# A change to a kernel

A Trainium2 kernel in raw Bass. Each change is traced through the code before it is run; then its result is given, and at the end why.

## The inputs

The reference program's inputs, by name, type and shape:

~~~text
L0_attn_hidden_states: float32 [16, 256, 128]
L0_attn_Wq: float32 [128, 128]
L0_attn_bq: float32 [128]
L0_attn_Wk: float32 [128, 128]
L0_attn_bk: float32 [128]
L0_attn_Wv: float32 [128, 128]
L0_attn_bv: float32 [128]
L0_attn_Wfq: float32 [128, 128]
L0_attn_bfq: float32 [128]
L0_attn_Wfk: float32 [128, 128]
L0_attn_bfk: float32 [128]
L0_ffn_norm_scale: float32 [128]
L0_ffn_gate_w: float32 [32, 128]
L0_ffn_gate_b: float32 [32]
L0_ffn_w1: float32 [32, 256, 128]
L0_ffn_b1: float32 [32, 256]
L0_ffn_w2: float32 [32, 128, 128]
L0_ffn_b2: float32 [32, 128]
~~~

## The kernel

This version passes the check below. Parts that the changes do not touch are left out, as marked.

~~~python
from contextlib import ExitStack
import concourse.bass as bass
from concourse import mybir
P = 128
H = 128
NTOK = 4096
NTILE = NTOK // P
NCHUNK = 2
CT = NTILE // NCHUNK
NE = 32
TOPK = 4
PAIRS = CT * TOPK
GT = 4
EW = 3 * H
ST = -(-(CT * TOPK + NE - 1) // (2 * GT)) * 2 * GT
NG = ST // GT
GW = GT * H
SLOTS = ST * P
NB = CT // 2
NHEAD = 16
HD = H // NHEAD
EPS = 1e-5
LIMIT = 7.0
NPHASE = 2 * NCHUNK
NRG = CT // GT
CG = 4
NCG = CT // CG
KVW = H + NHEAD
NGF = NCHUNK * NG
COMB0 = NGF - CT + 2
STORE_LAG = 5
ALU = mybir.AluOpType
ACT = mybir.ActivationFunctionType
F32 = mybir.dt.float32
BF16 = mybir.dt.bfloat16
I32 = mybir.dt.int32
U32 = mybir.dt.uint32
X_AXIS = mybir.AxisListType.X
def sweep(eng, lead, n, tail, body, cut=None, late=None):
    for k in range(lead):
        body(k, k % 2, k // 2)
    for first, stop, run in ((lead, cut or n, body), (cut or n, n, late)):
        if first < stop:
            with eng.Fori(0, (stop - first) // 2) as i:
                for r in range(2):
                    run(i * 2 + (first + r), r, i + first // 2)
    for k in range(n, n + tail):
        (late or body)(k, k % 2, k // 2)
def live(k, lag, n):
    return not isinstance(k, int) or 0 <= k - lag < n
def wait_count(eng, sem, count):
    if not isinstance(count, int) or count > 0:
        eng.wait_ge(sem, count)
def build(nc, x, wq, bq, wk, bk, wvT, bv, wfqT, bfq, wfkT, bfk,
          nscale, gwT, gate_b, w12T, b1, b2, out, xs, ys):
    with ExitStack() as ctx:
        def sb(name, shape, dt=F32):
            return ctx.enter_context(nc.sbuf_tensor(name, shape, dt))
        def sem(name):
            return ctx.enter_context(nc.semaphore(name))
        X = sb("X", [P, NTILE * H])
        U = sb("U", [P, NTILE * H])
        W = sb("W", [P, NE * EW])
        YG = sb("YG", [P, PAIRS, H])
# ... lines 65 to 73 left out
        before = sb("before", [P, P], BF16)
# ... lines 75 to 93 left out
        wfk_s = sb("wfk_s", [P, H])
        bqk_s = sb("bqk_s", [P, 2])
        qkvW = sb("qkvW", [P, 3 * H])
        abias_f = sb("abias_f", [96, 3 * H])
        abias_r = sb("abias_r", [96, 3 * H])
        abias_p = sb("abias_p", [96, 3 * H], BF16)
        st = sb("st", [P, CT * 6])
        sum2 = sb("sum2", [P, CT])
        dif = sb("dif", [P, CT])
        var = sb("var", [P, CT])
        vq = sb("vq", [P, 2 * CT])
        rs = sb("rs", [P, 2 * CT])
        nshift = sb("nshift", [P, CT])
# ... lines 107 to 122 left out
        base = sb("base", [P, NE])
# ... lines 124 to 132 left out
        wtop = sb("wtop", [P, NCHUNK * PAIRS])
# ... lines 134 to 136 left out
        esm = swish[:].rearrange("p s (a h) -> p s a h", a=4)
        ssum = sb("ssum", [P, 2, 4])
        vext = sb("vext", [P, 2, 2, H + 2])
        qT = hidT[:, 1].rearrange("p (s n) -> p s n", s=2)
        kvd = sb("kvd", [P, 2, KVW])
        drec = sb("drec", [P, 2, NHEAD])
        ctxs = sb("ctxs", [P, 2, H])
        PS = ctx.enter_context(nc.psum_tensor("PS", [P, 8, 512], F32))
        TP = [PS[:, 0, :], PS[:, 1, :]]
        H1 = [PS[:, 2:4, :].rearrange("p a n -> p (a n)"), PS[:, 4:6, :].rearrange("p a n -> p (a n)")]
        HT = PS[:, 6, :]
        YP = PS[:, 7, :]
        LOG = [PS[:, 2, 0:GT * NE], PS[:, 5, 0:GT * NE]]
        RANK = PS[:, 3, :]
        CNT = PS[0:NE, 4, 0:1]
        SPAN = PS[0:NE, 4, 2:3]
        BASE = PS[:, 4, 4:4 + NE]
        EID = PS[0:1, 4, 64:64 + ST]
        KV = PS[:, 6, 0:H + 2]
        CTX = PS[:, 7, 0:2 * KVW].rearrange("p (a n) -> p a n", a=2)
# ... lines 157 to 159 left out
        attn_loaded = sem("attn_loaded")
        w_loaded = sem("w_loaded")
        zero_ready = sem("zero_ready")
        filled = [sem(f"filled{c}") for c in range(NCHUNK)]
        const_step = sem("const_step")
        chain = sem("chain")
        stats_done = sem("stats_done")
        var_ready = sem("var_ready")
        std_ready = sem("std_ready")
        norm_ready = sem("norm_ready")
        u_done = sem("u_done")
        base_done = sem("base_done")
        uT_done = sem("uT_done")
# ... lines 173 to 201 left out
        gathered = [sem(f"gathered{r}") for r in range(2)]
        combined = sem("combined")
# ... lines 204 to 213 left out
        v_copied = sem("v_copied")
        q_turned = sem("q_turned")
        qT_ready = sem("qT_ready")
        kv_done = sem("kv_done")
        kvd_ready = sem("kvd_ready")
        ctx_done = sem("ctx_done")
        drec_ready = sem("drec_ready")
        ctxs_ready = sem("ctxs_ready")
        srec_ready = sem("srec_ready")
        attn_done = sem("attn_done")
# ... lines 224 to 230 left out
        ZW = PAIRS // 2 * H
        NZ = SLOTS * H // (P * ZW)
        assert NZ * P * ZW == SLOTS * H
        NSMALL, NATTN, NW = 3 + 6, 7 + 3, 1
        NCONST = 18
        block = ctx.enter_context(nc.Block())
        @block.sync
        def _(sp):
            for g in range(NRG):
                t = slice(g * GT, (g + 1) * GT)
                sp.dma_start(X[:, g * GW:(g + 1) * GW].rearrange("p (t h) -> p t h", h=H), x_v[0][:, t])\
                    .then_inc(x_loaded[g], 16)
            sp.dma_start(scale_col[:], nscale).then_inc(small_loaded, 16)
            sp.dma_start(gw[:], gwT).then_inc(small_loaded, 16)
            sp.dma_start(gb[:], gate_b.partition_broadcast(P)).then_inc(small_loaded, 16)
            for r in range(3):
                sp.dma_start(bias_f[NE * r:NE * r + NE, 0:2 * H], b1).then_inc(small_loaded, 16)
                sp.dma_start(bias_f[NE * r:NE * r + NE, 2 * H:3 * H], b2).then_inc(small_loaded, 16)
            sp.wait_ge(zero_ready, 1)
            for c in range(NCHUNK):
                for z in range(NZ):
                    sp.dma_start(xs[c].rearrange("(z p a) h -> z p (a h)", z=NZ, p=P)[z], zero)\
                        .then_inc(filled[c], 16)
                if c == 0:
                    for d in range(1, NCHUNK):
                        sp.dma_start(X[:, d * CT * H:(d + 1) * CT * H].rearrange("p (t h) -> p t h", h=H),
                                     x_v[d]).then_inc(x_rest_loaded, 16)
                    sp.dma_start(W[:], w12T).then_inc(w_loaded, 16)
            sp.wait_ge(bias_ready, 1)
            for q in range(3):
                sp.dma_start(bias3[q:q + 1, :].rearrange("o (e n) -> o e n", n=EW), bias_p[NE * q:NE * q + NE, :])\
                    .then_inc(bias3_loaded, 16)
            def experts(f):
                def load(c, k, r):
                    wait_count(sp, x_turned, k + (f * NGF + c * NG - 1))
                    sp.dma_start(xrow[:, r, :], xs_v[c][bass.ds(k, 1)].rearrange("g p n -> (g p) n"))\
                        .then_inc(xrow_loaded[r], 16)
                def store(c, k, r):
                    sp.wait_ge(yrow_ready, k + (f * NGF + c * NG + 1))
                    sp.dma_start(ys_v[c][bass.ds(k, 1)].rearrange("g p n -> (g p) n"), yrow[:, r, :])\
                        .then_inc(yrow_stored[r], 16)
                lead = STORE_LAG + 1
                for c in range(NCHUNK):
                    sp.wait_ge(scattered[c], 16 * PAIRS * (f + 1))
                    for k in range(lead):
                        load(c, k, k % 2)
                        if k >= STORE_LAG:
                            store(c, k - STORE_LAG, (k - STORE_LAG) % 2)
                        elif c:
                            store(c - 1, NG + k - STORE_LAG, (k - STORE_LAG) % 2)
                    with sp.Fori(0, (NG - lead) // 2) as i:
                        for r in range(2):
                            load(c, i * 2 + (lead + r), r)
                            store(c, i * 2 + (lead + r - STORE_LAG), (r + STORE_LAG) % 2)
                for k in range(NG - STORE_LAG, NG):
                    store(NCHUNK - 1, k, k % 2)
            for f in range(2):
                experts(f)
            for c in range(NCHUNK):
                for g in range(NCG):
                    sp.wait_ge(combined, PAIRS * (NCHUNK + c) + CG * TOPK * (g + 1))
                    t = c * CT + g * CG
                    sp.dma_start(out_v[c * NCG + g], X[:, t * H:(t + CG) * H].rearrange("p (t h) -> p t h", h=H))\
                        .then_inc(out_stored, 16)
            sp.wait_ge(out_stored, 16 * NCHUNK * NCG)
        @block.gpsimd
        def _(pool):
            made = [0]
            def step(ins):
                made[0] += 1
                ins.then_inc(const_step, 1)
# ... lines 302 to 331 left out
            assert made[0] == NCONST
            g.memset(YG[:, 0:PAIRS // 2, :], 0.0).then_inc(zero_ready, 1)
            def scatter(ph):
                c = ph % NCHUNK
# ... lines 336 to 348 left out
            def gather(ph):
# ... lines 350 to 355 left out
                for t in range(CT):
                    if ph and t % CG == 0:
                        pool.wait_ge(combined, PAIRS * (ph - 1) + TOPK * (t + CG))
                    wait_count(pool, gathered[t % 2], 16 * TOPK * ((ph * CT + t) // 2))
                    for k in range(TOPK):
                        i = c * PAIRS + t * TOPK + k
                        pool.indirect_dma_start(
                            out=YG[:, t * TOPK + k, :], out_offset=None,
                            in_=ys[c], in_offset=bass.IndirectOffsetOnAxis(ap=row[:, i:i + 1], axis=0),
                        ).then_inc(gathered[t % 2], 16)
            for f in range(2):
                for c in range(NCHUNK):
# ... lines 368 to 371 left out
        def _(act):
            a = nc.scalar
            for dst, src in ((wq_s, wq), (wk_s, wk), (wfq_s, wfqT), (wfk_s, wfkT)):
                act.dma_start(dst[:], src).then_inc(attn_loaded, 16)
            act.dma_start(qkvW[:, 2 * H:3 * H], wvT).then_inc(attn_loaded, 16)
            act.dma_start(bqk_s[:, 0:1], bq).then_inc(attn_loaded, 16)
            act.dma_start(bqk_s[:, 1:2], bk).then_inc(attn_loaded, 16)
            for n, src in enumerate((bfq, bfk, bv)):
                act.dma_start(abias_f[:, n * H:(n + 1) * H], src.partition_broadcast(96)).then_inc(attn_loaded, 16)
            def normalise(n):
                act.wait_ge(var_ready, n + 1)
                a.activation(vq[:], vq[:], ACT.Sqrt).then_inc(std_ready, 1)
            def route(ph, n):
                c = ph % NCHUNK
                normalise(n)
                act.wait_ge(norm_ready, n + 1)
                if ph >= NCHUNK:
                    act.wait_ge(scattered[c], 16 * PAIRS * (ph // NCHUNK))
                def rows(q):
                    for t in range(q * GT, (q + 1) * GT):
                        i = (c * CT + t) * H
                        a.activation(U[:, i:i + H], X[:, i:i + H], ACT.Identity, scale=rs[:, CT + t:CT + t + 1],
                                     bias=nshift[:, t:t + 1]).then_inc(u_done, 1)
                rows(0)
                if ph == 0:
                    act.wait_ge(small_loaded, 16 * NSMALL)
                for q in range(NRG):
                    if q + 1 < NRG:
                        rows(q + 1)
                    Q = ph * NRG + q
                    act.wait_ge(uT_done, Q + 1)
                    wait_count(act, logits_done, Q - 1)
                    a.activation(tT[:, q % 2, :], TP[q % 2], ACT.Copy, scale=scale_col[:, 0:1]).then_inc(tT_done, 1)
                act.wait_ge(dlog_ready, ph + 1)
                a.activation(elog[:], dlog[:], ACT.Exp).then_inc(elog_ready, 1)
            def experts(f):
                g0 = f * NGF
                def step(k, r, m):
                    s = 1 - r
                    if live(k, 0, NGF):
                        act.wait_ge(x_turned, k + (g0 + 1))
                        wait_count(act, h1_done, k + (g0 - 1))
                        a.activation(xT[:, r, :], TP[r], ACT.Copy, scale=scale_col[:, 0:1]).then_inc(xT_ready, 1)
                    if live(k, 3, NGF):
                        act.wait_ge(hid_turned, k + (g0 - 2))
                        wait_count(act, y_done, k + (g0 - 4))
                        a.activation(hidT[:, s, :], HT, ACT.Copy).then_inc(hidT_ready, 1)
                    if live(k, 1, NGF):
                        act.wait_ge(glu_ready, k + g0)
                        wait_count(act, hid_ready, k + (g0 - 2))
                        a.activation(swish[:, s, :], glu[:, s, :], ACT.Gelu_apprx_sigmoid).then_inc(swish_ready, 1)
                sweep(act, 6, NGF, 3, step)
            def attention(c, n):
                n0 = c * NB
                normalise(n)
                act.wait_ge(norm_ready, n + 1)
                def norm_rows(k, s):
                    wait_count(act, a_turned, k + (n0 - 1))
                    for i in range(2):
                        t = k * 2 + i
                        a.activation(arow[:, s, i * H:(i + 1) * H], X[:, bass.ds((t + c * CT) * H, H)], ACT.Identity,
                                     scale=rs[:, bass.ds(t, 1)], bias=nshift[:, bass.ds(t, 1)]).then_inc(arow_ready, 1)
                def step(k, r, m):
                    s = 1 - r
                    if live(k, 0, NB):
                        act.wait_ge(a_turned, k + (n0 + 1))
                        wait_count(act, qkv_done, k + (n0 - 1))
                        a.activation(aT[:, r, :], PS[:, 0, 0:2 * H], ACT.Copy).then_inc(aT_ready, 1)
                    if live(k, -1, NB):
                        norm_rows(k + 1, s)
                    if live(k, 1, NB):
                        act.wait_ge(nmax_ready, k + n0)
                        wait_count(act, kv_done, k + (n0 - 2))
                        for i in range(4):
                            a.activation(esm[:, s, i, :], PS[:, 2 + 2 * s + i // 2, (i % 2) * H:(i % 2 + 1) * H], ACT.Exp,
                                         bias=nmax[:, s, i:i + 1], accum_out=ssum[:, s, i:i + 1]).then_inc(esm_ready, 1)
                    if live(k, 2, NB):
                        act.wait_ge(q_turned, k + (n0 - 1))
                        wait_count(act, ctx_done, k + (n0 - 3))
                        a.activation(qT[:, r, :], PS[:, 1, 0:2 * H], ACT.Copy).then_inc(qT_ready, 1)
                    if live(k, 1, NB):
                        act.wait_ge(srec_ready, k + n0)
                        for i in range(2):
                            a.activation(vext[:, s, i, 0:H], PS[:, 2 + 2 * s + i, 2 * H:3 * H], ACT.Copy,
                                         scale=vext[:, s, i, H:H + 1]).then_inc(v_copied, 1)
                norm_rows(0, 0)
                sweep(act, 4, NB - 2, 5, step)
            for c in range(NCHUNK):
                route(c, c)
# ... lines 461 to 466 left out
        def _(dve):
            v = nc.vector
            linked = [0]
            def link(ins):
                linked[0] += 1
                ins.then_inc(chain, 1)
                dve.wait_ge(chain, linked[0])
            def stats(t, tile):
                v.bn_stats(st[:, bass.ds(tile * 6, 6)], X[:, bass.ds(t * H, H)]).then_inc(stats_done, 1)
            def normalise(n, rows):
                dve.wait_ge(stats_done, CT * (n + 1))
                s6 = st[:].rearrange("p (t s) -> p s t", s=6)
                link(v.tensor_tensor(sum2[:], s6[:, 1, :], s6[:, 4, :], ALU.add))
                link(v.tensor_tensor(dif[:], s6[:, 1, :], s6[:, 4, :], ALU.subtract))
                link(v.tensor_tensor(var[:], s6[:, 2, :], s6[:, 5, :], ALU.add))
                link(v.scalar_tensor_tensor(dif[:], dif[:], 0.25, dif[:], ALU.mult, ALU.mult))
                link(v.scalar_tensor_tensor(var[:], var[:], 1.0 / H, dif[:], ALU.mult, ALU.add))
                link(v.tensor_scalar(vq[:, 0:CT], var[:], EPS, None, ALU.add))
                v.scalar_tensor_tensor(vq[:, CT:2 * CT], vq[:, 0:CT], EPS, var[:], ALU.mult, ALU.add)\
                    .then_inc(var_ready, 1)
                dve.wait_ge(std_ready, n + 1)
                link(v.reciprocal(rs[:], vq[:]))
                v.scalar_tensor_tensor(nshift[:], sum2[:], -0.5, rs[:, rows], ALU.mult, ALU.mult)\
                    .then_inc(norm_ready, 1)
            def route(ph, n):
                c = ph % NCHUNK
                normalise(n, slice(CT, 2 * CT))
                link(v.tensor_scalar(bscale[:], rs[:, 0:CT], 0.5, 1.0, ALU.mult, ALU.add))
                link(v.scalar_tensor_tensor(bshift[:], sum2[:], -0.25, rs[:, 0:CT], ALU.mult, ALU.mult))
                def residual(q):
                    dve.wait_ge(u_done, CT * ph + (q + 1) * GT)
                    for t in range(q * GT, (q + 1) * GT):
                        xt = X[:, (c * CT + t) * H:(c * CT + t + 1) * H]
                        v.tensor_scalar(xt, xt, bscale[:, t:t + 1], bshift[:, t:t + 1],
                                        ALU.mult, ALU.add).then_inc(base_done, 1)
                residual(0)
                residual(1)
                if ph == 0:
                    dve.wait_ge(small_loaded, 16 * NSMALL)
                for q in range(NRG):
                    Q = ph * NRG + q
# ... lines 508 to 535 left out
                v.tensor_tensor(dlog[:].rearrange("p (t k) -> p t k", k=TOPK), t8[:, :, 0:TOPK],
                                t8[:, :, 0:1].broadcast_to(tk), ALU.subtract).then_inc(dlog_ready, 1)
                dve.wait_ge(counted, ph + 1)
                link(v.tensor_copy(counts[:], CNT))
                link(v.tensor_scalar(over[:], steps128[:], counts[:, 0:1], None, ALU.is_lt))
                with nc.allow_low_precision(reason="integers up to 16"):
                    v.tensor_reduce(ntiles[:], over[:], X_AXIS, ALU.add).then_inc(ntiles_ready, 1)
                dve.wait_ge(spans_done, ph + 1)
                v.tensor_copy(base[:], BASE).then_inc(based, 1)
                v.tensor_copy(span[:], SPAN).then_inc(based, 1)
                dve.wait_ge(based, 2 * ph + 2)
                def rows(first, stop):
                    n = stop - first
                    wh = where[:, first * NE:stop * NE].rearrange("p (t e) -> p t e", e=NE)
# ... lines 550 to 566 left out
                rows(0, GT)
                v.tensor_scalar(ended[:], slot_no[:], span[:, 0:1], None, ALU.is_ge).then_inc(ended_ready, 1)
                rows(GT, CT)
                dve.wait_ge(eid_done, ph + 1)
# ... lines 571 to 581 left out
            def split(src, rest, dst):
                link(v.tensor_copy(dst[:], src[:]))
                link(v.tensor_tensor(rest[:], src[:], dst[:], ALU.subtract))
                for q in (1, 2):
                    link(v.tensor_copy(dst[NE * q:NE * q + NE, :], rest[NE * q:NE * q + NE, :]))
                link(v.tensor_tensor(rest[64:96, :], rest[64:96, :], dst[64:96, :], ALU.subtract))
                v.tensor_copy(dst[64:96, :], rest[64:96, :]).then_inc(bias_ready, 1)
            def experts(f):
                g0, ph = f * NGF, f * NCHUNK
                def step(k, r, m, combining=False):
                    s = 1 - r
                    h1 = H1[s].rearrange("p (q g f) -> p g q f", q=GT, g=2)
                    t = k - COMB0
                    adding = combining and live(t, 0, CT)
                    def add(j):
                        if not adding:
                            return
                        if j == 0:
                            dve.wait_ge(gathered[r], (m + (ph * CT - COMB0) // 2 + 1) * (16 * TOPK))
                        else:
                            dve.wait_ge(combined, t * TOPK + (PAIRS * ph + j))
                        xt = X[:, bass.ds(t * H, H)]
                        v.scalar_tensor_tensor(xt, YG[:, bass.ds(t * TOPK + j, 1), :].rearrange("p o h -> p (o h)"),
                                               wtop[:, bass.ds(t * TOPK + j, 1)], xt, ALU.mult, ALU.add)\
                            .then_inc(combined, 1)
                    if live(k, 4, NGF):
                        dve.wait_ge(y_done, k + (g0 - 3))
                        wait_count(dve, yrow_stored[r], (m + (g0 // 2 - 2)) * 16)
                        v.tensor_copy(yrow[:, r, :], YP).then_inc(yrow_ready, 1)
                    add(0)
                    if live(k, 1, NGF):
                        dve.wait_ge(h1_done, k + g0)
                        wait_count(dve, swish_ready, k + (g0 - 2))
                        v.tensor_scalar(glu[:, s, :].rearrange("p (q f) -> p q f", q=GT), h1[:, 0],
                                        LIMIT, None, ALU.min).then_inc(glu_ready, 1)
                    add(1)
                    if live(k, 1, NGF):
                        wait_count(dve, hid_ready, k + (g0 - 2))
                        v.tensor_scalar(lin[:, s, :].rearrange("p (q f) -> p q f", q=GT), h1[:, 1],
                                        -LIMIT, LIMIT, ALU.max, ALU.min).then_inc(lin_ready, 1)
                    add(2)
                    if live(k, 1, NGF):
                        dve.wait_ge(swish_ready, k + g0)
                        dve.wait_ge(lin_ready, k + g0)
                        wait_count(dve, hid_turned, k + (g0 - 2))
                        v.scalar_tensor_tensor(hid[:, s, :], lin[:, s, :], 1.0, swish[:, s, :], ALU.add, ALU.mult)\
                            .then_inc(hid_ready, 1)
                    add(3)
                    if adding and f == 0:
                        dve.wait_ge(combined, t * TOPK + (PAIRS * ph + TOPK))
                        stats(t, t)
                dve.wait_ge(base_done, CT * (ph + 1))
                sweep(dve, 6, NGF, 4, step, COMB0, lambda k, r, m: step(k, r, m, True))
            def combine(ph):
                c = ph % NCHUNK
                dve.wait_ge(base_done, CT * (ph + 1))
                for g in range(NCG):
                    tiles = range(g * CG, g * CG + CG)
                    for r in range(2):
                        dve.wait_ge(gathered[r], 16 * TOPK * ((ph * CT + (g + 1) * CG) // 2))
                    for k in range(TOPK):
                        for t in tiles:
                            if k:
                                dve.wait_ge(combined, PAIRS * ph + CG * TOPK * g + CG * (k - 1) + t % CG + 1)
                            xt = X[:, (c * CT + t) * H:(c * CT + t + 1) * H]
                            w = c * PAIRS + t * TOPK + k
                            v.scalar_tensor_tensor(xt, YG[:, t * TOPK + k, :], wtop[:, w:w + 1], xt,
                                                   ALU.mult, ALU.add).then_inc(combined, 1)
                    if ph < NCHUNK:
                        for t in tiles:
                            dve.wait_ge(combined, PAIRS * ph + CG * TOPK * (g + 1) - CG + t % CG + 1)
                            stats(c * CT + t, t)
            def attention(c, n):
                n0 = c * NB
                normalise(n, slice(0, CT))
                def step(k, r, m):
                    s = 1 - r
                    if live(k, 1, NB):
                        dve.wait_ge(qkv_done, k + n0)
                        v.tensor_reduce(nmax[:, s, :].rearrange("p (a b) -> p a b", a=2),
                                        PS[:, 2 + 2 * s:4 + 2 * s, 0:2 * H].rearrange("p a (b h) -> p a b h", b=2),
                                        X_AXIS, ALU.max, negate=True).then_inc(nmax_ready, 1)
                    if live(k, 2, NB):
                        dve.wait_ge(kv_done, k + (n0 - 1))
                        wait_count(dve, ctx_done, k + (n0 - 3))
                        v.tensor_tensor(kvd[:, r, 0:H], KV[:, 0:H], headblock[:], ALU.mult).then_inc(kvd_ready, 1)
                        v.tensor_tensor(kvd[:, r, H:KVW], headcol[:], KV[:, H:H + 1].broadcast_to([P, NHEAD]),
                                        ALU.mult).then_inc(kvd_ready, 1)
                    if live(k, 1, NB):
                        dve.wait_ge(esm_ready, (k + n0) * 4)
                        wait_count(dve, kv_done, k + (n0 - 2))
                        v.reciprocal(vext[:, s, :, H:H + 1],
                                     ssum[:, s, :].rearrange("p (a b) -> p a b", b=2)[:, :, 1:2]).then_inc(srec_ready, 1)
                    if live(k, 3, NB):
                        dve.wait_ge(ctx_done, k + (n0 - 2))
                        v.reciprocal(drec[:], CTX[:, :, H:KVW]).then_inc(drec_ready, 1)
                        dve.wait_ge(drec_ready, k + (n0 - 2))
                        v.tensor_tensor(ctxs[:].rearrange("p a (h d) -> p a h d", d=HD),
                                        CTX[:, :, 0:H].rearrange("p a (h d) -> p a h d", d=HD),
                                        drec[:].rearrange("p a (h o) -> p a h o", o=1).broadcast_to([P, 2, NHEAD, HD]),
                                        ALU.mult).then_inc(ctxs_ready, 1)
                        dve.wait_ge(ctxs_ready, k + (n0 - 2))
                        xt = X[:, bass.ds((k - 3) * (2 * H) + c * CT * H, 2 * H)]
                        v.tensor_tensor(xt, xt, ctxs[:].rearrange("p a n -> p (a n)"), ALU.add).then_inc(attn_done, 1)
                        for i in range(2):
                            t = (k - 3) * 2 + i
                            dve.wait_ge(attn_done, k + (n0 - 2))
                            stats(t + c * CT, t)
                sweep(dve, 4, NB, 3, step)
                dve.wait_ge(attn_done, n0 + NB)
            dve.wait_ge(const_step, NCONST)
            for c in range(NCHUNK):
                for t in range(CT):
                    if c:
                        dve.wait_ge(x_rest_loaded, 16 * (NCHUNK - 1))
                    elif t % GT == 0:
                        dve.wait_ge(x_loaded[t // GT], 16)
                    stats(c * CT + t, t)
                route(c, c)
                if c == 0:
                    split(bias_f, bias_r, bias_p)
            link(v.memset(parts_on[:], 0.0))
            for r in range(3):
                link(v.memset(parts_on[NE * r:NE * r + 1, :], 1.0))
            for s in range(2):
                link(v.memset(vext[:, s, :, H:H + 2], 1.0))
            dve.wait_ge(fold_done, 1)
            dve.wait_ge(attn_loaded, 16 * NATTN)
            v.tensor_copy(qkvW[:, 0:2 * H], PS[:, 6, 0:2 * H]).then_inc(fold_copied, 1)
            link(v.tensor_tensor(abias_f[:, 0:2 * H], abias_f[:, 0:2 * H], PS[0:96, 7, 0:2 * H], ALU.add))
            split(abias_f, abias_r, abias_p)
            experts(0)
            for c in range(NCHUNK):
                if c:
                    combine(c)
                attention(c, NCHUNK + 2 * c)
                route(NCHUNK + c, NCHUNK + 2 * c + 1)
            experts(1)
            combine(NPHASE - 1)
        @block.tensor
        def _(pe):
            te = nc.tensor
            def turn(dst, src, n):
                for q in range(n):
                    last = te.transpose(dst[:, q * P:(q + 1) * P], src[:, q * H:(q + 1) * H], ident[:])
                return last
            def route(ph):
                c = ph % NCHUNK
                def turned(q):
                    pe.wait_ge(u_done, CT * ph + (q + 1) * GT)
                    wait_count(pe, tT_done, ph * NRG + q - 1)
                    t0 = (c * CT + q * GT) * H
                    turn(TP[q % 2], U[:, t0:t0 + GW], GT).then_inc(uT_done, 1)
                def scores(q):
                    pe.wait_ge(tT_done, ph * NRG + q + 1)
                    wait_count(pe, logits_copied, ph * NRG + q - 1)
                    for i in range(GT):
                        last = te.matmul(LOG[q % 2][:, i * NE:(i + 1) * NE], tT[:, q % 2, i * P:(i + 1) * P], gw[:],
                                         start=True, stop=True)
                    last.then_inc(logits_done, 1)
                def rank(q):
                    pe.wait_ge(mask_ready, ph * NRG + q + 1)
                    if q == 0:
                        wait_count(pe, route_done, ph)
                    for i in range(q * GT, (q + 1) * GT):
                        m = mask[:, i * NE:(i + 1) * NE]
                        n = CT - 1 - i
                        te.matmul(RANK[:, i * NE:(i + 1) * NE], before[:], m, start=(i == 0), stop=(i in (0, CT - 1)))
                        if n:
                            te.matmul(RANK[:, (i + 1) * NE:CT * NE].rearrange("p (t e) -> p t e", e=NE), ones[:],
                                      m.rearrange("p (o e) -> p o e", o=1).broadcast_to([P, n, NE]),
                                      start=(i == 0), stop=False)
                        last = te.matmul(CNT, m, ones[:, 0:1], start=(i == 0), stop=(i == CT - 1))
                    return last
                turned(0)
                for q in range(NRG):
                    if q + 1 < NRG:
                        turned(q + 1)
                    scores(q)
                    if q >= 2:
                        rank(q - 2)
                rank(NRG - 2)
                rank(NRG - 1).then_inc(counted, 1)
                pe.wait_ge(ntiles_ready, ph + 1)
                te.matmul(SPAN, ends[:], ntiles[:], start=True, stop=True)
                te.matmul(BASE, ntiles[:, 0:1].broadcast_to([NE, P]), starts128[:], start=True, stop=True)\
                    .then_inc(spans_done, 1)
                pe.wait_ge(ended_ready, ph + 1)
                pe.wait_ge(based, 2 * ph + 2)
                te.matmul(EID, ones[0:NE, 0:1], ended[:], start=True, stop=True).then_inc(eid_done, 1)
            def experts(f):
                g0 = f * NGF
                def experts_of(g):
                    _, es = nc.values_load_multi_w_load_instructions(
                        eid[0:1, bass.ds(g * GT, GT)], engines=[te.engine], min_val=0, max_val=(NE - 1) * EW,
                        skip_runtime_bounds_check_because="the router cuts them to NE - 1 times EW")
                    return es
                def step(k, r, m):
                    s = 1 - r
                    if live(k, 0, NGF):
                        pe.wait_ge(xrow_loaded[r], (m + (g0 // 2 + 1)) * 16)
                        wait_count(pe, xT_ready, k + (g0 - 1))
                        turn(TP[r], xrow[:, r, :], GT).then_inc(x_turned, 1)
                    if live(k, 3, NGF):
                        pe.wait_ge(hid_ready, k + (g0 - 2))
                        wait_count(pe, hidT_ready, k + (g0 - 3))
                        turn(HT, hid[:, s, :], GT).then_inc(hid_turned, 1)
                    if live(k, 1, NGF):
                        es = experts_of(k - 1)
                        pe.wait_ge(xT_ready, k + g0)
                        wait_count(pe, glu_ready, k + (g0 - 2))
                        wait_count(pe, lin_ready, k + (g0 - 2))
                        for q in range(GT):
                            h1 = H1[s][:, q * 2 * H:(q + 1) * 2 * H]
                            te.matmul(h1, ones[0:3, :], bias3[:, bass.ds(es[q], 2 * H)], start=True, stop=False)
                            last = te.matmul(h1, xT[:, s, q * P:(q + 1) * P], W[:, bass.ds(es[q], 2 * H)],
                                             start=False, stop=True)
                        last.then_inc(h1_done, 1)
                    if live(k, 3, NGF):
                        es = experts_of(k - 3)
                        pe.wait_ge(hidT_ready, k + (g0 - 2))
                        wait_count(pe, yrow_ready, k + (g0 - 3))
                        for q in range(GT):
                            y = YP[:, q * H:(q + 1) * H]
                            te.matmul(y, ones[0:3, :], bias3[:, bass.ds(es[q] + 2 * H, H)], start=True, stop=False)
                            last = te.matmul(y, hidT[:, s, q * P:(q + 1) * P], W[:, bass.ds(es[q] + 2 * H, H)],
                                             start=False, stop=True)
                        last.then_inc(y_done, 1)
                sweep(pe, 4, NGF, 3, step)
            def attention(c):
                n0 = c * NB
                def step(k, r, m):
                    s = 1 - r
                    if live(k, 0, NB):
                        pe.wait_ge(arow_ready, (k + (n0 + 1)) * 2)
                        wait_count(pe, aT_ready, k + n0)
                        turn(PS[:, 0, :], arow[:, r, :], 2).then_inc(a_turned, 1)
                    if live(k, 1, NB):
                        pe.wait_ge(aT_ready, k + n0)
                        wait_count(pe, v_copied, (k + (n0 - 2)) * 2)
                        for i in range(2):
                            o = PS[:, 2 + 2 * s + i, 0:3 * H]
                            te.matmul(o, parts_on[:], abias_p[:], start=True, stop=False)
                            last = te.matmul(o, aT[:, s, i * P:(i + 1) * P], qkvW[:], start=False, stop=True)
                        last.then_inc(qkv_done, 1)
                    if live(k, 2, NB):
                        pe.wait_ge(esm_ready, (k + (n0 - 1)) * 4)
                        wait_count(pe, qT_ready, k + (n0 - 2))
                        for i in range(2):
                            last = te.transpose(PS[:, 1, i * P:(i + 1) * P], esm[:, r, 2 * i, :], ident[:])
                        last.then_inc(q_turned, 1)
                        pe.wait_ge(v_copied, (k + (n0 - 1)) * 2)
                        wait_count(pe, kvd_ready, (k + (n0 - 2)) * 2)
                        for i in range(2):
                            last = te.matmul(KV, esm[:, r, 2 * i + 1, :], vext[:, r, i, :], start=(i == 0), stop=(i == 1))
                        last.then_inc(kv_done, 1)
                    if live(k, 3, NB):
                        pe.wait_ge(kvd_ready, (k + (n0 - 2)) * 2)
                        pe.wait_ge(qT_ready, k + (n0 - 2))
                        wait_count(pe, attn_done, k + (n0 - 3))
                        for i in range(2):
                            last = te.matmul(CTX[:, i, :], qT[:, s, i * P:(i + 1) * P], kvd[:, s, :],
                                             start=True, stop=True)
                        last.then_inc(ctx_done, 1)
                sweep(pe, 4, NB, 3, step)
            pe.wait_ge(const_step, NCONST)
            pe.wait_ge(small_loaded, 16 * NSMALL)
            for c in range(NCHUNK):
                route(c)
            pe.wait_ge(attn_loaded, 16 * NATTN)
            for n, (w, wf) in enumerate(((wq_s, wfq_s), (wk_s, wfk_s))):
                te.matmul(PS[:, 6, n * H:(n + 1) * H], w[:], wf[:], start=True, stop=True)
            for n, wf in enumerate((wfq_s, wfk_s)):
                last = te.matmul(PS[0:96, 7, n * H:(n + 1) * H], bqk_s[:, n:n + 1].broadcast_to([P, 96]), wf[:],
                                 start=True, stop=True)
            last.then_inc(fold_done, 1)
            pe.wait_ge(w_loaded, 16 * NW)
            pe.wait_ge(bias3_loaded, 16 * 3)
            pe.wait_ge(bias_ready, 2)
            for f in range(2):
                pe.wait_ge(route_done, (f + 1) * NCHUNK)
                experts(f)
                if f == 0:
                    pe.wait_ge(yrow_ready, NGF)
                    for c in range(NCHUNK):
                        if c:
# ... lines 868 to 870 left out
def kernel(L0_attn_hidden_states, L0_attn_Wq, L0_attn_bq, L0_attn_Wk, L0_attn_bk, L0_attn_Wv, L0_attn_bv,
# ... lines 872 to 894 left out
    for name, a in laid:
        a = np.ascontiguousarray(a)
        arrays["in_" + name] = a
        args.append(nc.dram_tensor("in_" + name, a.shape, mybir.dt.from_np(a.dtype), kind="ExternalInput").ap())
    out = nc.dram_tensor("out", (NTOK, H), F32, kind="ExternalOutput").ap()
    xs = [nc.dram_tensor(f"xs{c}", (SLOTS, H), F32, kind="Internal").ap() for c in range(NCHUNK)]
    ys = [nc.dram_tensor(f"ys{c}", (SLOTS, H), F32, kind="Internal").ap() for c in range(NCHUNK)]
# ... lines 902 to 905 left out
~~~

## The check

Each version is built for the chip and then run in the instruction-level simulator with its race detector on. The run must end, and the outputs must be finite and agree with the reference within bounds. A version can fail by a data race, a semaphore race, a deadlock, NaN or inf, wrong values, a read of memory that it has not written, or a refusal by the build. The simulator fills memory that was never written with NaN and refuses most reads of bytes that still belong to an earlier tile.

## Change 1, to the kernel above

~~~diff
--- before.py
+++ after.py
@@ -27,7 +27,9 @@
 NCG = CT // CG
 KVW = H + NHEAD
 NGF = NCHUNK * NG
-COMB0 = NGF - CT + 2
+COMB_A = NGF - CT + 2
+COMB_B = 2
+CTB = CT * 5 // 8
 STORE_LAG = 5
 ALU = mybir.AluOpType
 ACT = mybir.ActivationFunctionType
@@ -97,7 +99,7 @@
         abias_f = sb("abias_f", [96, 3 * H])
         abias_r = sb("abias_r", [96, 3 * H])
         abias_p = sb("abias_p", [96, 3 * H], BF16)
-        st = sb("st", [P, CT * 6])
+        st = sb("st", [P, NTILE * 6])
         sum2 = sb("sum2", [P, CT])
         dif = sb("dif", [P, CT])
         var = sb("var", [P, CT])
@@ -163,7 +165,7 @@
         filled = [sem(f"filled{c}") for c in range(NCHUNK)]
         const_step = sem("const_step")
         chain = sem("chain")
-        stats_done = sem("stats_done")
+        stats_done = [sem(f"stats_done{c}") for c in range(NCHUNK)]
         var_ready = sem("var_ready")
         std_ready = sem("std_ready")
         norm_ready = sem("norm_ready")
@@ -439,16 +441,16 @@
                         a.activation(aT[:, r, :], PS[:, 0, 0:2 * H], ACT.Copy).then_inc(aT_ready, 1)
                     if live(k, -1, NB):
                         norm_rows(k + 1, s)
+                    if live(k, 2, NB):
+                        act.wait_ge(q_turned, k + (n0 - 1))
+                        wait_count(act, ctx_done, k + (n0 - 3))
+                        a.activation(qT[:, r, :], PS[:, 1, 0:2 * H], ACT.Copy).then_inc(qT_ready, 1)
                     if live(k, 1, NB):
                         act.wait_ge(nmax_ready, k + n0)
                         wait_count(act, kv_done, k + (n0 - 2))
                         for i in range(4):
                             a.activation(esm[:, s, i, :], PS[:, 2 + 2 * s + i // 2, (i % 2) * H:(i % 2 + 1) * H], ACT.Exp,
                                          bias=nmax[:, s, i:i + 1], accum_out=ssum[:, s, i:i + 1]).then_inc(esm_ready, 1)
-                    if live(k, 2, NB):
-                        act.wait_ge(q_turned, k + (n0 - 1))
-                        wait_count(act, ctx_done, k + (n0 - 3))
-                        a.activation(qT[:, r, :], PS[:, 1, 0:2 * H], ACT.Copy).then_inc(qT_ready, 1)
                     if live(k, 1, NB):
                         act.wait_ge(srec_ready, k + n0)
                         for i in range(2):
@@ -471,11 +473,11 @@
                 linked[0] += 1
                 ins.then_inc(chain, 1)
                 dve.wait_ge(chain, linked[0])
-            def stats(t, tile):
-                v.bn_stats(st[:, bass.ds(tile * 6, 6)], X[:, bass.ds(t * H, H)]).then_inc(stats_done, 1)
-            def normalise(n, rows):
-                dve.wait_ge(stats_done, CT * (n + 1))
-                s6 = st[:].rearrange("p (t s) -> p s t", s=6)
+            def stats(t, c):
+                v.bn_stats(st[:, bass.ds(t * 6, 6)], X[:, bass.ds(t * H, H)]).then_inc(stats_done[c], 1)
+            def normalise(c, done, n, rows):
+                dve.wait_ge(stats_done[c], CT * done)
+                s6 = st[:, c * CT * 6:(c + 1) * CT * 6].rearrange("p (t s) -> p s t", s=6)
                 link(v.tensor_tensor(sum2[:], s6[:, 1, :], s6[:, 4, :], ALU.add))
                 link(v.tensor_tensor(dif[:], s6[:, 1, :], s6[:, 4, :], ALU.subtract))
                 link(v.tensor_tensor(var[:], s6[:, 2, :], s6[:, 5, :], ALU.add))
@@ -490,7 +492,7 @@
                     .then_inc(norm_ready, 1)
             def route(ph, n):
                 c = ph % NCHUNK
-                normalise(n, slice(CT, 2 * CT))
+                normalise(c, 1 if ph < NCHUNK else 3, n, slice(CT, 2 * CT))
                 link(v.tensor_scalar(bscale[:], rs[:, 0:CT], 0.5, 1.0, ALU.mult, ALU.add))
                 link(v.scalar_tensor_tensor(bshift[:], sum2[:], -0.25, rs[:, 0:CT], ALU.mult, ALU.mult))
                 def residual(q):
@@ -586,24 +588,32 @@
                     link(v.tensor_copy(dst[NE * q:NE * q + NE, :], rest[NE * q:NE * q + NE, :]))
                 link(v.tensor_tensor(rest[64:96, :], rest[64:96, :], dst[64:96, :], ALU.subtract))
                 v.tensor_copy(dst[64:96, :], rest[64:96, :]).then_inc(bias_ready, 1)
+            class Combine:
+                def __init__(self, t, r, m, c, f):
+                    self.t, self.r, self.m, self.c, self.f, self.ph = t, r, m, c, f, f * NCHUNK + c
+                def add(self, j):
+                    t, base = self.t, PAIRS * self.ph
+                    if j == 0:
+                        dve.wait_ge(gathered[self.r], (self.m + (self.ph * CT // 2 + 1)) * (16 * TOPK))
+                    else:
+                        dve.wait_ge(combined, t * TOPK + (base + j))
+                    xt = X[:, bass.ds(t * H + self.c * CT * H, H)]
+                    v.scalar_tensor_tensor(xt, YG[:, bass.ds(t * TOPK + j, 1), :].rearrange("p o h -> p (o h)"),
+                                           wtop[:, bass.ds(t * TOPK + (self.c * PAIRS + j), 1)], xt,
+                                           ALU.mult, ALU.add).then_inc(combined, 1)
+                def stats(self):
+                    dve.wait_ge(combined, self.t * TOPK + (PAIRS * self.ph + TOPK))
+                    stats(self.t + self.c * CT, self.c)
             def experts(f):
                 g0, ph = f * NGF, f * NCHUNK
                 def step(k, r, m, combining=False):
                     s = 1 - r
                     h1 = H1[s].rearrange("p (q g f) -> p g q f", q=GT, g=2)
-                    t = k - COMB0
-                    adding = combining and live(t, 0, CT)
+                    adding = combining and live(k, COMB_A, CT)
+                    tile = Combine(k - COMB_A, r, m - COMB_A // 2, 0, f)
                     def add(j):
-                        if not adding:
-                            return
-                        if j == 0:
-                            dve.wait_ge(gathered[r], (m + (ph * CT - COMB0) // 2 + 1) * (16 * TOPK))
-                        else:
-                            dve.wait_ge(combined, t * TOPK + (PAIRS * ph + j))
-                        xt = X[:, bass.ds(t * H, H)]
-                        v.scalar_tensor_tensor(xt, YG[:, bass.ds(t * TOPK + j, 1), :].rearrange("p o h -> p (o h)"),
-                                               wtop[:, bass.ds(t * TOPK + j, 1)], xt, ALU.mult, ALU.add)\
-                            .then_inc(combined, 1)
+                        if adding:
+                            tile.add(j)
                     if live(k, 4, NGF):
                         dve.wait_ge(y_done, k + (g0 - 3))
                         wait_count(dve, yrow_stored[r], (m + (g0 // 2 - 2)) * 16)
@@ -628,39 +638,58 @@
                             .then_inc(hid_ready, 1)
                     add(3)
                     if adding and f == 0:
-                        dve.wait_ge(combined, t * TOPK + (PAIRS * ph + TOPK))
-                        stats(t, t)
+                        tile.stats()
                 dve.wait_ge(base_done, CT * (ph + 1))
-                sweep(dve, 6, NGF, 4, step, COMB0, lambda k, r, m: step(k, r, m, True))
-            def combine(ph):
+                sweep(dve, 6, NGF, 4, step, COMB_A, lambda k, r, m: step(k, r, m, True))
+            def combine(ph, first):
                 c = ph % NCHUNK
                 dve.wait_ge(base_done, CT * (ph + 1))
-                for g in range(NCG):
-                    tiles = range(g * CG, g * CG + CG)
+                for t0 in range(first, CT, 2):
                     for r in range(2):
-                        dve.wait_ge(gathered[r], 16 * TOPK * ((ph * CT + (g + 1) * CG) // 2))
+                        dve.wait_ge(gathered[r], 16 * TOPK * ((ph * CT + t0) // 2 + 1))
                     for k in range(TOPK):
-                        for t in tiles:
+                        for t in (t0, t0 + 1):
                             if k:
-                                dve.wait_ge(combined, PAIRS * ph + CG * TOPK * g + CG * (k - 1) + t % CG + 1)
+                                dve.wait_ge(combined, PAIRS * ph + TOPK * t0 + 2 * (k - 1) + t % 2 + 1)
                             xt = X[:, (c * CT + t) * H:(c * CT + t + 1) * H]
                             w = c * PAIRS + t * TOPK + k
                             v.scalar_tensor_tensor(xt, YG[:, t * TOPK + k, :], wtop[:, w:w + 1], xt,
                                                    ALU.mult, ALU.add).then_inc(combined, 1)
                     if ph < NCHUNK:
-                        for t in tiles:
-                            dve.wait_ge(combined, PAIRS * ph + CG * TOPK * (g + 1) - CG + t % CG + 1)
-                            stats(c * CT + t, t)
+                        for t in (t0, t0 + 1):
+                            dve.wait_ge(combined, PAIRS * ph + TOPK * (t0 + 2) - 2 + t % 2 + 1)
+                            stats(c * CT + t, c)
             def attention(c, n):
                 n0 = c * NB
-                normalise(n, slice(0, CT))
+                normalise(c, 2, n, slice(0, CT))
                 def step(k, r, m):
                     s = 1 - r
+                    tile = Combine(k - COMB_B, r, m - COMB_B // 2, NCHUNK - 1, 0) if c == 0 else None
+                    def add(j):
+                        if tile and live(k, COMB_B, CTB):
+                            tile.add(j)
                     if live(k, 1, NB):
                         dve.wait_ge(qkv_done, k + n0)
                         v.tensor_reduce(nmax[:, s, :].rearrange("p (a b) -> p a b", a=2),
                                         PS[:, 2 + 2 * s:4 + 2 * s, 0:2 * H].rearrange("p a (b h) -> p a b h", b=2),
                                         X_AXIS, ALU.max, negate=True).then_inc(nmax_ready, 1)
+                    add(0)
+                    if live(k, 3, NB):
+                        dve.wait_ge(ctx_done, k + (n0 - 2))
+                        v.reciprocal(drec[:], CTX[:, :, H:KVW]).then_inc(drec_ready, 1)
+                        add(1)
+                        dve.wait_ge(drec_ready, k + (n0 - 2))
+                        v.tensor_tensor(ctxs[:].rearrange("p a (h d) -> p a h d", d=HD),
+                                        CTX[:, :, 0:H].rearrange("p a (h d) -> p a h d", d=HD),
+                                        drec[:].rearrange("p a (h o) -> p a h o", o=1).broadcast_to([P, 2, NHEAD, HD]),
+                                        ALU.mult).then_inc(ctxs_ready, 1)
+                        add(2)
+                        dve.wait_ge(ctxs_ready, k + (n0 - 2))
+                        xt = X[:, bass.ds((k - 3) * (2 * H) + c * CT * H, 2 * H)]
+                        v.tensor_tensor(xt, xt, ctxs[:].rearrange("p a n -> p (a n)"), ALU.add).then_inc(attn_done, 1)
+                    else:
+                        add(1)
+                        add(2)
                     if live(k, 2, NB):
                         dve.wait_ge(kv_done, k + (n0 - 1))
                         wait_count(dve, ctx_done, k + (n0 - 3))
@@ -672,21 +701,13 @@
                         wait_count(dve, kv_done, k + (n0 - 2))
                         v.reciprocal(vext[:, s, :, H:H + 1],
                                      ssum[:, s, :].rearrange("p (a b) -> p a b", b=2)[:, :, 1:2]).then_inc(srec_ready, 1)
+                    add(3)
                     if live(k, 3, NB):
-                        dve.wait_ge(ctx_done, k + (n0 - 2))
-                        v.reciprocal(drec[:], CTX[:, :, H:KVW]).then_inc(drec_ready, 1)
-                        dve.wait_ge(drec_ready, k + (n0 - 2))
-                        v.tensor_tensor(ctxs[:].rearrange("p a (h d) -> p a h d", d=HD),
-                                        CTX[:, :, 0:H].rearrange("p a (h d) -> p a h d", d=HD),
-                                        drec[:].rearrange("p a (h o) -> p a h o", o=1).broadcast_to([P, 2, NHEAD, HD]),
-                                        ALU.mult).then_inc(ctxs_ready, 1)
-                        dve.wait_ge(ctxs_ready, k + (n0 - 2))
-                        xt = X[:, bass.ds((k - 3) * (2 * H) + c * CT * H, 2 * H)]
-                        v.tensor_tensor(xt, xt, ctxs[:].rearrange("p a n -> p (a n)"), ALU.add).then_inc(attn_done, 1)
+                        dve.wait_ge(attn_done, k + (n0 - 2))
                         for i in range(2):
-                            t = (k - 3) * 2 + i
-                            dve.wait_ge(attn_done, k + (n0 - 2))
-                            stats(t + c * CT, t)
+                            stats((k - 3) * 2 + (i + c * CT), c)
+                    if tile and live(k, COMB_B, CTB):
+                        tile.stats()
                 sweep(dve, 4, NB, 3, step)
                 dve.wait_ge(attn_done, n0 + NB)
             dve.wait_ge(const_step, NCONST)
@@ -696,7 +717,7 @@
                         dve.wait_ge(x_rest_loaded, 16 * (NCHUNK - 1))
                     elif t % GT == 0:
                         dve.wait_ge(x_loaded[t // GT], 16)
-                    stats(c * CT + t, t)
+                    stats(c * CT + t, c)
                 route(c, c)
                 if c == 0:
                     split(bias_f, bias_r, bias_p)
@@ -713,11 +734,11 @@
             experts(0)
             for c in range(NCHUNK):
                 if c:
-                    combine(c)
+                    combine(c, CTB)
                 attention(c, NCHUNK + 2 * c)
                 route(NCHUNK + c, NCHUNK + 2 * c + 1)
             experts(1)
-            combine(NPHASE - 1)
+            combine(NPHASE - 1, 0)
         @block.tensor
         def _(pe):
             te = nc.tensor
@@ -830,11 +851,6 @@
                         for i in range(2):
                             last = te.transpose(PS[:, 1, i * P:(i + 1) * P], esm[:, r, 2 * i, :], ident[:])
                         last.then_inc(q_turned, 1)
-                        pe.wait_ge(v_copied, (k + (n0 - 1)) * 2)
-                        wait_count(pe, kvd_ready, (k + (n0 - 2)) * 2)
-                        for i in range(2):
-                            last = te.matmul(KV, esm[:, r, 2 * i + 1, :], vext[:, r, i, :], start=(i == 0), stop=(i == 1))
-                        last.then_inc(kv_done, 1)
                     if live(k, 3, NB):
                         pe.wait_ge(kvd_ready, (k + (n0 - 2)) * 2)
                         pe.wait_ge(qT_ready, k + (n0 - 2))
@@ -843,6 +859,12 @@
                             last = te.matmul(CTX[:, i, :], qT[:, s, i * P:(i + 1) * P], kvd[:, s, :],
                                              start=True, stop=True)
                         last.then_inc(ctx_done, 1)
+                    if live(k, 2, NB):
+                        pe.wait_ge(v_copied, (k + (n0 - 1)) * 2)
+                        wait_count(pe, kvd_ready, (k + (n0 - 2)) * 2)
+                        for i in range(2):
+                            last = te.matmul(KV, esm[:, r, 2 * i + 1, :], vext[:, r, i, :], start=(i == 0), stop=(i == 1))
+                        last.then_inc(kv_done, 1)
                 sweep(pe, 4, NB, 3, step)
             pe.wait_ge(const_step, NCONST)
             pe.wait_ge(small_loaded, 16 * NSMALL)
~~~

### Trace

1. The diff, hunk by hunk.
 - Constants: `COMB0` becomes `COMB_A`, with the same formula; `COMB_B = 2` and `CTB = CT * 5 // 8` are new.
 - `st` grows from `CT * 6` to `NTILE * 6` floats.
 - `stats_done` becomes one semaphore per chunk.
 - ACT attention: the `qT` copy (bank 1) moves ahead of the `esm` exponentials.
 - DVE `stats`/`normalise`: index `st` by global tile and wait on `stats_done[c]` with a `done` multiple.
 - DVE `route`: passes `1 if ph < NCHUNK else 3`.
 - New class `Combine`: the add and stats steps on X, YG, wtop, `gathered`, `combined`.
 - DVE `experts`: uses `Combine` at `k - COMB_A`.
 - `combine(ph, first)`: works in pairs of tiles from `first`.
 - DVE `attention`: interleaves chunk 1's adds at `k - COMB_B`, and moves the CTX part ahead of kvd.
 - Initial stats and `combine` calls: new arguments `CTB` and 0.
 - PE attention: the KV matmuls (bank 6) move after the CTX matmuls (bank 7).

2. Constants: CT = 16, PAIRS = 64, ST = ceil(95/8)*8 = 96, NG = 24, NGF = 48, NB = 8. So COMB_A = 34 and CTB = 10. `st` grows by 384 bytes per partition, which is small.

3. Is the `st` and `stats_done` accounting consistent? For chunk 0, the initial stats give 16 (route waits CT*1), experts(0) adds 16 (attention waits CT*2 = 32), and attention adds 16 (second route waits 48). Slices `st[:, c*96:(c+1)*96]` match `t*6` with t global. In attention, `(k-3)*2 + (i + c*CT)` is also global. Writes of chunk 1 statistics during attention(0) touch columns 96 to 191, while chunk 0's are read from 0 to 95. Chunk 0's accounting closes; chunk 1's depends on all 16 of its tiles being combined.

4. Is `Combine` in experts equal to the old code? At k = 34: r = 0, m = 17, so `self.m` = 0 and f = 0, ph = 0. The wait is `gathered[0] >= (0+0+1)*64`. Old: (17 - 17 + 1)*64. Same. At k = 49: t = 15, r = 1, m = 24, `self.m` = 7, wait 8*64 on `gathered[1]`, which received tiles 1, 3, ..., 15. The sweep there is `sweep(dve, 6, NGF, 4, ...)`, so k runs to 51 and covers 49. All 16 tiles are added, and `combined` = 64 after experts(0). The inner `stats(...)` in the method resolves to the enclosing function, since class scope is not searched.

5. Does the PE/ACT/DVE reorder in attention make a cycle? At step k, PE does turn(k), qkv(k-1), q turn(k-2), CTX(k-3), KV(k-2).
 - CTX(k-3) needs `kvd_ready >= 2(k-2)`, given by DVE at step k-1, and `qT_ready >= k-2`, given by ACT at step k-1.
 - KV(k-2) needs `v_copied >= 2(k-1)`, from ACT step k-1.
 - DVE at step k waits `qkv_done >= k`, then `ctx_done >= k-2`, then `kv_done >= k-1`, the order in which PE now issues them, then `esm_ready >= 4k`.
 - ACT at step k waits `q_turned >= k-1` (PE step k, behind only esm of step k-1), then `nmax_ready >= k` (DVE's first operation), then `srec_ready >= k`.
 Every wait points to an earlier step or an earlier place in the same step, so no cycle arises there.

6. Are the banks still guarded? KV's `start` clears bits in bank 6 and is preceded by `kvd_ready >= 2(k-2)`, DVE's reads of the previous KV. CTX in bank 7 is preceded by `attn_done >= k-3`, which follows DVE's reads of the previous CTX. Bank 1 for q waits `qT_ready`. `qT` and `esm` overwrites retain their `ctx_done` and `kv_done` waits. The PSUM page's rule, keep two engines off one bank and quadrant, is met by these waits.

7. The new adds in attention(0), first trips. `Combine(k - 2, r, m - 1, 1, 0)` has ph = 1. At k = 2: t = 0, r = 0, m = 1, `self.m` = 0. Wait `gathered[0] >= (0 + 8 + 1)*64` = 576; phase 0 gives 8 tiles * 64 = 512 on that semaphore and tile 0 of phase 1 gives 64 more. Correct. Then `combined >= 0 + 64 + j` for j = 1, 2, 3, matching 64 plus the adds already made. At k = 5, inside the hardware loop: m = 2, r = 1, t = 3, `self.m` = 1, wait 640; `gathered[1]` has 512 + 64 (tile 1) + 64 (tile 3). Correct.
 Pool's gather of phase 1 waits `combined >= 4*(t+4)`, at most 64, already reached. So the gather is not held by these adds.

8. Is chunk 1's residual in X ordered before these adds? `base_done` is only awaited to 16 in experts(0), and `combine(1, ...)` waits 32 later. Between residual(1) and the first add DVE runs many `link` operations that wait for a later DVE instruction's completion. The PSUM page states that VectorE's queue is strict FIFO, and ACT's reads were closed by `u_done`. No failure is evident there.

9. Last trips. How many tiles does attention(0) combine? The call is `sweep(dve, 4, NB, 3, step)`. The lead gives k = 0..3, `Fori(0, (8-4)//2)` gives k = 4..7, and `range(n, n + tail)` gives k = 8, 9, 10. `live(k, COMB_B, CTB)` admits 0 <= k - 2 < 10, so k = 2..11. There is no k = 11. The tiles actually combined are t = 0..8, nine of them: the last is k = 10, t = 8. Tile 9 is not added, and its `stats` does not run.
 `combined` after attention(0) is 64 + 9*4 = 100.

10. Does something else supply tile 9? Next on DVE comes `route(2, 1)`, with no adds, then `combine(c, CTB)` = `combine(1, 10)`, whose loop is `range(10, 16, 2)`. Tile 9 is skipped by both. Only DVE's two printed add sites increment `combined`.

11. What does `combine(1, 10)` do? `base_done >= 32` holds. `gathered[r] >= 64 * ((16 + 10)//2 + 1)` = 896 is reachable: seven tiles (8 + 6) by parity, since gather runs on to tile 15 without further `combined` progress. k = 0 adds for t = 10 and 11, bringing `combined` to 102. k = 1, t = 10: `combined >= 64 + 4*10 + 2*0 + 0 + 1` = 105. The value is 102 and the next increment stands behind this wait on the same engine. DVE stops for ever.
 Sync's `combined >= PAIRS * (NCHUNK + c) + ...` is at least 144 and also never arrives, so nothing is stored.

12. Rest of the new code: `combine(3, 0)` at t0 = 0, k = 1 waits 192 + 0 + 0 + 0 + 1, after two adds on 192: consistent if 192 had been reached. The lines of scatter, gather's head and PE's tail are left out; they cannot raise `combined` on DVE's behalf as far as the printed lines show.

13. Weighing. The reorder and chunk 0's statistics close. The sweep's tail of 3 ends at k = 10 while ten tiles from k = 2 need k = 11. The four missing increments leave DVE waiting for 105 with 102 on `combined`, on every schedule. Any wrong values from the lost tile could come only after this wait. The forecast is a hang in `combine(1, CTB)`.

Verdict before the run: it deadlocks (chance of passing: 3 in 100).

### Result

The version deadlocked.

~~~text
DeadlockException: Deadlock detected!
simulate(): machine quiescent with 14 timeline(s) still parked — deadlock:
  Core 0: DVE waits for an instruction of its own.
  The program has branches, so an instruction said to be still to come may never run.
  Core 0: DVE is stuck at I-4082 (TensorScalarPtr, kernel.py:656): combined (Sem155) is 102 and must be >= 105. DVE I-4082 (TensorScalarPtr, kernel.py:656) would add 1, but DVE is stuck at it; 101 more instructions would add to it.
  Core 0: SP is stuck at I-226 (DMACopy, kernel.py:268): x_turned (Sem140) is 48 and must be
~~~

## Trying a fix

Steps 9 to 11 found this fault: in DVE's line, 102 is `combined` after the first two adds of `combine(1, CTB)` and 105 the count that presumes tile 9 was added. SP's line is cut. A trip k = 11 must be supplied.

~~~diff
--- before.py
+++ after.py
@@ -709,5 +709,5 @@
                     if tile and live(k, COMB_B, CTB):
                         tile.stats()
-                sweep(dve, 4, NB, 3, step)
+                sweep(dve, 4, NB, 4, step)
                 dve.wait_ge(attn_done, n0 + NB)
             dve.wait_ge(const_step, NCONST)
~~~

Trip 11 has r = 1 and m = 5, so tile 9 waits for 832 on `gathered[1]`, which five odd tiles supply, and `combined` ends at 104. `combine(1, CTB)` then starts on its count, and chunk 1 gets 32 statistics. For c = 1 the extra trip is empty. A fault in attention(1) or the second experts pass may still be hidden, though their printed counts close. Chance of passing: 90 in 100.

The patched version passed the check.

The run confirms that `combine(1, CTB)` gets past its wait and that no later fault shows, though the patched version was not run on a chip. The patch cures the fault and gives up none of the change. By the printed counts `CTB` = 8 would also fit the old tail, with two tiles fewer interleaved (not run). "which five odd tiles supply" is false: five tiles give 320 of the 832, phase 0 the other 512.

## Why change 1 failed

The deciding rule is the code's own count: a wait for at least an absolute count is met only once that many increments have been made. Before the change, `combine(1)` made all of chunk 1's adds itself, and attention's longest lag of 3 over 8 steps just fitted the tail. A chip would hang too (not run): the Trainium skill's page "Debugging Trainium Hangs" names unsatisfiable semaphore waits as a usual cause.

The trace in hindsight. The forecast of the trace was right. Steps 9 and 11 decided it.

False steps:
- Step 3, "touch columns 96 to 191": nine tiles write columns 96 to 149.
- Step 5, "behind only esm of step k-1": PE's q turn also waits on `qT_ready` and stands behind the waits on `arow_ready`, `aT_ready` and `v_copied`. These come from earlier ACT steps, so no cycle follows.
- Step 10, "`route(2, 1)`": the call is route(2, 3).
- Step 11, "seven tiles (8 + 6)": fourteen, and 14 * 64 = 896.

The message shows SP parked earlier, at `x_turned`, before the 144 wait.

Step 8's doubt about `base_done` was closed by FIFO order and the `link` waits on later instructions, not by a wait on `base_done`; the patched version leaves those lines alone and passed, which settles it for the simulator only. Step 12 rested partly on left-out lines.

To carry over. When work with its own lag and length is folded into an existing software-pipelined sweep, check that lead, loop and tail reach lag + length - 1, and that the later loop's start and absolute semaphore counts match what was really done.
